# A change to a kernel

A Trainium2 kernel in raw Bass for eight cores. Each change is traced through the code before it is run; then its result is given, and at the end why.

## The inputs

From the reference program:

~~~python
kernel_name = 'mk_seq_postln_d1_jaxref_1024_fc5a3f'
def setup_inputs(seed: int = 0):
    np.random.seed(seed)
    _w = jnp.asarray
    def _L0_attn_setup():
        import jax, jax.numpy as jnp
        import numpy as np
        NUM_HEADS = 16
        key = jax.random.key(seed)
        ks = jax.random.split(key, 9)
        B, L, D = (8, 1024, 1024)
        H, dk, dv = (NUM_HEADS, 64, 64)
        s = 0.02
        return {'x': jax.random.normal(ks[0], (B, L, D), dtype=jnp.float32), 'Wq': jax.random.normal(ks[1], (D, H * dk), dtype=jnp.float32) * s, 'bq': jax.random.normal(ks[2], (H * dk,), dtype=jnp.float32) * s, 'Wk': jax.random.normal(ks[3], (D, H * dk), dtype=jnp.float32) * s, 'bk': jax.random.normal(ks[4], (H * dk,), dtype=jnp.float32) * s, 'Wv': jax.random.normal(ks[5], (D, H * dv), dtype=jnp.float32) * s, 'bv': jax.random.normal(ks[6], (H * dv,), dtype=jnp.float32) * s, 'Wo': jax.random.normal(ks[7], (H * dv, D), dtype=jnp.float32) * s, 'bo': jax.random.normal(ks[8], (D,), dtype=jnp.float32) * s}
    _L0_attn_in = _L0_attn_setup()
    def _L0_ffn_setup():
        import jax, jax.numpy as jnp
        import numpy as np
        EPS = 1e-05
        def _quantize(W):
            gamma = jnp.mean(jnp.abs(W))
            return jnp.clip(jnp.round(W / (gamma + EPS)), -1.0, 1.0)
        key = jax.random.key(seed)
        k_x, k_w1, k_b1, k_w2, k_b2 = jax.random.split(key, 5)
        n_embd = 1024
        d_ff = 4 * n_embd
        B, S = (4, 4096)
        bound1 = 1.0 / np.sqrt(n_embd)
        bound2 = 1.0 / np.sqrt(d_ff)
        x = jax.random.normal(k_x, (B, S, n_embd), dtype=jnp.float32)
        W1 = jax.random.uniform(k_w1, (d_ff, n_embd), jnp.float32, -bound1, bound1)
        b1 = jax.random.uniform(k_b1, (d_ff,), jnp.float32, -bound1, bound1)
        W2 = jax.random.uniform(k_w2, (n_embd, d_ff), jnp.float32, -bound2, bound2)
        b2 = jax.random.uniform(k_b2, (n_embd,), jnp.float32, -bound2, bound2)
        return {'x': x, 'W1': W1, 'b1': b1, 'W2': W2, 'b2': b2}
    _L0_ffn_in = _L0_ffn_setup()
    _d = {
        "L0_attn_x": _L0_attn_in["x"],
        "L0_attn_Wq": _L0_attn_in["Wq"],
        "L0_attn_bq": _L0_attn_in["bq"],
        "L0_attn_Wk": _L0_attn_in["Wk"],
        "L0_attn_bk": _L0_attn_in["bk"],
        "L0_attn_Wv": _L0_attn_in["Wv"],
        "L0_attn_bv": _L0_attn_in["bv"],
        "L0_attn_Wo": _L0_attn_in["Wo"],
        "L0_attn_bo": _L0_attn_in["bo"],
        "L0_ffn_W1": _L0_ffn_in["W1"],
        "L0_ffn_b1": _L0_ffn_in["b1"],
        "L0_ffn_W2": _L0_ffn_in["W2"],
        "L0_ffn_b2": _L0_ffn_in["b2"],
    }
    _x0 = _d["L0_attn_x"]
    _d["L0_attn_x"] = jax.random.normal(jax.random.fold_in(jax.random.key(seed), 1), (2, 8192, 1024), dtype=_x0.dtype)
    del _x0
    return _d
~~~

## The kernel

This version passes the check below. Parts that the changes do not touch are left out, as marked.

~~~python
import numpy as np
import concourse.bass as bass
import concourse.mybir as mybir
from concourse.bass_utils import run_bass_kernel_spmd
from contextlib import ExitStack
F32 = mybir.dt.float32
BF16 = mybir.dt.bfloat16
AF = mybir.ActivationFunctionType
ALU = mybir.AluOpType
AX = mybir.AxisListType
AP = bass.AP
NB = 4
NP = 8
STEPS = 64
HSTEPS = NP * STEPS
TOTAL = NB * HSTEPS
DRAIN = 3
PTR = 10
QR = 3
WR = 6
CR = 4
OR = 4
O_AT = 28
SOFT_SCALE = float(2.0 ** -10)
LN_EPS = 1e-5
QN = 4096 * 1024
RECS = 8
X_LAG = 30
NORM_LAG = 3
EARLY = 3
LN_GAP = 13
RATE = 3.22
EXP_SLOTS = 4.2
PAUSE = 8
def slots_of(group):
    return {"f2": 64, "s": 1}.get(group[0], 16)
def ffn_groups(h, first=0):
    return ([("o", h, t) for t in range(first, 4)] + [("f1", h, i) for i in range(16)]
            + [("f2", h, i) for i in range(4)])
PRO = ([("k", 0, m) for m in range(4)] + [("q", 0, 0)] + [("v", 0, f) for f in range(4)])
WSUM = {("v", 1, 3): ("s", 0, 0), ("q", 2, 1): ("s", 0, 1)}
ATT = ([("q", 0, m) for m in range(1, 4)] + [("k", h, m) for h in range(1, 4) for m in range(4)]
       + [("v", h, f) for h in range(1, 4) for f in range(4)]
       + [("q", h, m) for h in range(1, 4) for m in range(4)]
       + [g for h in range(3) for g in ffn_groups(h)] + [("o", NB - 1, t) for t in range(EARLY)])
ATT = [x for g in ATT for x in ([g, WSUM[g]] if g in WSUM else [g])]
E1 = 8
TAIL = ([("e1", NB - 1, i) for i in range(E1 // 2)] + [("o", NB - 1, 3)]
        + [("e1", NB - 1, i) for i in range(E1 // 2, E1)] + [("f1", NB - 1, i) for i in range(E1, 16)]
        + [("g1", NB - 1, i) for i in range(E1)] + [("f2", NB - 1, i) for i in range(4)])
HIDDEN = {"e1": (0, 384), "f1": (0, 512), "g1": (384, 512)}
GROUPS = PRO + ATT + TAIL
GIDX = {g: i for i, g in enumerate(GROUPS)}
NPRO, NATT = len(PRO), len(PRO) + len(ATT)
UNITS = [(p, g, (b + i) % 2, odd) for p in range(NB * NP) for b in range(16) for i in range(2)
         for g in (2 * b, 2 * b + 1) for odd in range(2)]
def value_count(p, g):
    return 64 * p + 4 * (g // 2) + 3 + g % 2
def is_switch(group, k):
    return k % 8 == 4 if group[0] == "f2" else k == 8
def plan():
    due, after = [0.0] * len(UNITS), TOTAL + 2.0
    for u in reversed(range(len(UNITS))):
        p, g, _, _ = UNITS[u]
        due[u] = min(STEPS * p + 2 * g + PTR - 2 + 0.67, after)
        after = due[u] - (2.3 if u % 128 == 0 else 0.34)
    rows, at, sums = [], {}, {}
    clock, last_exp, exp_before = 0.0, 0.0, 0.0
    u, value_free = 0, 0.0
    G, k, filler_free, filler_step = NPRO, 0, 0.0, 1
    credit = 0.0
    for s in range(TOTAL + DRAIN):
        row, kind = [], ""
        if s < TOTAL:
            clock = max(clock, exp_before + 0.5) + 1
            exp_before, last_exp = last_exp, max(last_exp, clock + 1.2) + EXP_SLOTS
            credit = min(credit + RATE, 4.5)
        else:
            credit = 99.0
        while credit >= 1:
            value = (u < len(UNITS) and s >= STEPS * UNITS[u][0] + 2 * UNITS[u][1] + 3 and clock >= value_free
                     and not (kind == "value" and u % 8 == 4))
            fill = s < TOTAL and G < NATT and s >= filler_step and clock >= filler_free
            if fill:
                switch = is_switch(GROUPS[G], k)
                if kind == "fill" and switch:
                    fill = False
                if k == slots_of(GROUPS[G]) - 1 and (clock < value_free or u % 128 > 120):
                    fill = False
            if value and (not fill or due[u] <= s + len(row) / 3):
                row.append(UNITS[u])
                kind = "value"
                u += 1
                if u % 128 == 0:
                    value_free = clock + 1 + PAUSE
                    sums[u // 128 - 1] = s
            elif fill:
                row.append(G)
                kind = "fill"
                at.setdefault(G, []).append(s)
                k += 1
                if k == slots_of(GROUPS[G]):
                    G, k, filler_free = G + 1, 0, clock + 1 + PAUSE
                    name, h, i = GROUPS[G]
                    if name == "o":
                        filler_step = HSTEPS * h + STEPS * (2 * i + 2) + O_AT
                        if h > 0:
                            filler_step = max(filler_step, at[GIDX["f2", h - 1, i // 2 * 2 + 1]][-1] + X_LAG)
# ... lines 109 to 117 left out
SLOTS, FILL_AT, SUMS_AT = plan()
ENDS = {FILL_AT[G][-1]: G for G in range(NPRO, NATT)}
SUMS_TAKEN = {s: p for p, s in SUMS_AT.items()}
NORM_OF = {next((t for t in range(s + NORM_LAG, s + NORM_LAG + 3) if t in SUMS_TAKEN), s + NORM_LAG): G
           for s, G in ENDS.items()}
def bank(G):
    if G < NPRO:
        return G % 3, G - 3
    if G < NATT:
        return 0, (G - 1 if G > NPRO else 6)
    i = G - NATT
    return i % 3, (G - 3 if i >= 3 else G - 1 if i == 0 else -1)
BY_ACT = {G for G in range(NATT, len(GROUPS)) if GROUPS[G][0] in HIDDEN}
TAKEN = {G: 2 * sum(1 for k in range(G) if (k in BY_ACT) == (G in BY_ACT)) for G in range(len(GROUPS))}
def side_plan():
    ends, taken = set(ENDS), set(SUMS_AT.values())
    norm, prep = {}, {}
    def is_free(s, long):
        near = (s - 1, s, s + 1, s + 2) if long else (s - 1, s, s + 1)
        return not (s in norm or any(n in ends or n in taken for n in near))
# ... lines 138 to 141 left out
                s += 1
            norm[s] = (p, k)
            s += 1
    s = 6
    for i in range(128):
        while not is_free(s, i >= 64) or i >= 64 and s + 1 in norm:
            s += 1
# ... lines 149 to 151 left out
NORM, PREP = side_plan()
NORMED = {p: s for s, (p, k) in NORM.items() if k == RECS + 1}
assert all(NORMED[NP * h + 2 * t + 1] < FILL_AT[GIDX["o", h, t]][0] for _, h, t in ATT if _ == "o")
QUANT_AT = {i - 64: s for s, i in PREP.items() if i >= 64}
SUMMED = {i // 32: s for s, i in PREP.items() if i in (31, 63)}
assert all(SUMMED[w] + 4 < FILL_AT[GIDX["s", 0, w]][0] < QUANT_AT[32 * w] for w in range(2))
CHUNKS = [c for G, (kind, h, i) in enumerate(GROUPS)
          for c in ([(G, i, True)] if kind in HIDDEN else
                    [(G, 16 + (i % 2) * 8 + k, k == 7) for k in range(8)] if kind == "f2" else [])]
CHUNK = {}
for number, (G, _, _) in enumerate(CHUNKS):
    CHUNK.setdefault(G, number)
CHUNK_INC = [sum(1 for _, _, last in CHUNKS[:c + 1] if not last) for c in range(len(CHUNKS))]
def chunk_use(c, last):
    at, i = FILL_AT[CHUNKS[c][0]], CHUNKS[c][1]
    return at[15 * last] if i < 16 else at[i % 8 * 8 + 7 * last]
assert all(QUANT_AT[2 * c + 1] + 10 < chunk_use(c, 0) for c in range(32))
STAGED = [g for g in PRO + ATT if g[0] == "q" or (g[0] in "kv" and g[1] >= 1)]
SIDX = {g: i for i, g in enumerate(STAGED)}
def staged_count(n, ring):
    return sum(32 if STAGED[k][0] == "q" else 16 for k in range(n + 1) if k % ring == n % ring)
SR = 3
KV_AT = 26
def build_nc():
    nc = bass.Bass("TRN2", target_bir_lowering=False)
    def dram(name, shape, dtype=F32, kind="ExternalInput"):
        return nc.dram_tensor(name, shape, dtype, kind=kind)
    xh = dram("x", [2048, 1024])
    xth = dram("xT", [NB, 128, 4096])
    wh = {k: dram(n, [128, 8192]) for k, n in (("q", "Wq"), ("k", "Wk"), ("v", "Wv"))}
# ... lines 182 to 192 left out
    def alloc(name, shape, dtype):
        at = off[0]
        nbytes = shape[-1] * (2 if dtype == BF16 else 4)
        off[0] = at + ((nbytes + 31) // 32) * 32
        assert off[0] <= 229344, f"sbuf overflow at {name}: {off[0]}"
        return nc.alloc_sbuf_tensor_at(name, shape, dtype, offset=at)
    K = alloc("K", [128, 4096], BF16)
    V = alloc("V", [128, 8192], BF16)
    Q = alloc("Q", [128, QR * 1024], BF16)
    PT = alloc("PT", [128, PTR * 1024], BF16)
# ... lines 203 to 226 left out
    W = {"k": alloc("Wk_sb", [128, 8192], BF16), "v": alloc("Wv_sb", [128, 8192], BF16)}
    C0 = off[0]
    W["q"] = alloc("Wq_sb", [128, 8192], BF16)
    xT = [alloc(f"xT{i}", [128, 4096], BF16) for i in range(3)]
    bk_bc = alloc("bk_bc", [128, 1024], F32)
    bq_bc = alloc("bq_bc", [128, 1024], F32)
    off[0] = A0
    Wo = alloc("Wo_sb", [128, 8192], BF16)
# ... lines 235 to 240 left out
    with ExitStack() as es:
        E = es.enter_context
        psS = E(nc.psum_tensor("psS", [128, 2048], F32))
        psO = E(nc.psum_tensor("psO", [128, 1024], F32))
        psF = E(nc.psum_tensor("psF", [128, 1024], F32))
        def sem(name):
            return E(nc.semaphore(name))
        sW = {k: sem(f"sW{k}") for k in "kqvo"}
        sXT = [sem(f"sXT{i}") for i in range(3)]
        sBias, sBias2 = sem("sBias"), sem("sBias2")
        sStg = [sem(f"sStg{i}") for i in range(SR)]
        sQ = [sem(f"sQ{i}") for i in range(QR)]
# ... lines 253 to 260 left out
        pS, pV, pF, pW, pX = sem("pS"), sem("pV"), sem("pF"), sem("pW"), sem("pX")
        pT = sem("pT")
        aExp, aEv = sem("aExp"), sem("aEv")
        vInit, vEv, vO, vRec, vMul = sem("vInit"), sem("vEv"), sem("vO"), sem("vRec"), sem("vMul")
# ... lines 265 to 267 left out
        blk = E(nc.Block())
        def out_banks(G):
            i = bank(G)[0]
            if i == 0:
                return psF[:, 0:512], psF[:, 512:1024]
            at = (i - 1) * 1024
            return psS[:, at:at + 512], psS[:, at + 512:at + 1024]
        @blk.gpsimd
        def _(e):
            def load_xt(h):
                e.dma_start(xT[h % 3][:, :], AP(xth, h * 524288, [[4096, 128], [1, 4096]])
                            ).then_inc(sXT[h % 3], 16)
            def load_w(k):
                e.dma_start(W[k][:, :], wh[k].ap()[:, :]).then_inc(sW[k], 16)
            e.memset(mhalf[:, :], -0.5).then_inc(gInit, 1)
            load_xt(0)
            load_w("k")
            load_w("q")
            load_w("v")
            load_xt(1)
            load_xt(2)
            def load_x1(h, t):
                if h > 0:
                    e.wait_ge(sY[t], 16 * h)
                e.dma_start(x1[:, t * 1024:t * 1024 + 1024],
                            AP(xh, (h * 512 + t * 128) * 1024, [[1024, 128], [1, 1024]])).then_inc(sX1[t], 16)
            def add_bo(h, t):
                e.wait_ge(sX1[t], 16 * (h + 1))
                e.tensor_tensor(x1[:, t * 1024:t * 1024 + 1024], x1[:, t * 1024:t * 1024 + 1024],
                                bo_bc[:, :], ALU.add).then_inc(gBo, 1)
            def add_b2(h, t):
                e.wait_ge(vLn1, 4 * h + t + 1)
                e.tensor_tensor(x1[:, t * 1024:t * 1024 + 1024], x1[:, t * 1024:t * 1024 + 1024],
                                b2_bc[:, :], ALU.add).then_inc(gB2, 1)
            def inverse_std(t, n):
                inverse[0] += 1
                e.wait_ge(vMv, inverse[0])
                if inverse[0] > 1:
                    e.wait_ge(gRstd, inverse[0] - 1)
                e.tensor_scalar(vareps[:, 0:n], AP(mv, 2 * t + 1, [[8, 128], [2, n]]), LN_EPS, None, ALU.add
                                ).then_inc(gVar, 1)
                e.wait_ge(gVar, inverse[0])
                e.tensor_tensor(rstd[:, t:t + n], vareps[:, 0:n], mhalf[:, 0:n], ALU.pow).then_inc(gRstd, 1)
# ... lines 311 to 313 left out
            for s in range(TOTAL):
# ... lines 315 to 318 left out
                if s in ENDS:
                    kind, h, i = GROUPS[ENDS[s]]
                    if (kind, h, i) == ("q", 0, 3):
                        e.wait_ge(pF, ENDS[s] + 1)
                        load_xt(3)
                    if kind == "v" and 4 * (h - 1) + i < 8:
                        m = 4 * (h - 1) + i
                        if m == 0:
                            e.wait_ge(pF, GIDX["k", 3, 3] + 1)
                        e.dma_start(Wo[:, m * 1024:m * 1024 + 1024],
                                    AP(woh, m * 131072, [[1024, 128], [1, 1024]])).then_inc(sW["o"], 16)
                    if kind == "q" and h == 1:
                        load_x1(0, i)
# ... lines 332 to 350 left out
        def _(e):
            e.dma_start(bk_bc[:, :], AP(bkh, 0, [[0, 128], [1, 1024]])).then_inc(sBias, 16)
            e.dma_start(bq_bc[:, :], AP(bqh, 0, [[0, 128], [1, 1024]])).then_inc(sBias, 16)
            e.dma_start(bvc[:, :], bvh.ap()[:, :]).then_inc(sBias, 16)
            e.dma_start(b1c[:, :], b1h.ap()[:, :]).then_inc(sBias, 16)
            def store_stage(G):
                kind, h, m = GROUPS[G]
                e.wait_ge(vEv, 2 * G + 2)
                n = SIDX[kind, h, m]
                at = (n % SR) * 1024
                if kind == "v":
                    e.dma_start(AP(vsh, (8 * h + 2 * m) * 65536, [[512, 128], [65536, 2], [1, 512]]),
                                stg[:, at:at + 1024]).then_inc(sStg[n % SR], 16)
                    return
                if kind == "k":
                    e.dma_start(AP(ksh, (4 * h + m) * 131072, [[1024, 128], [1, 1024]]),
                                stg[:, at:at + 1024]).then_inc(sStg[n % SR], 16)
                    return
                for par in range(2):
                    e.dma_start(AP(qsh, (8 * h + 2 * m + par) * 65536, [[1024, 64], [1, 1024]]),
                                stg[64 * par:64 * par + 64, at:at + 1024]).then_inc(sStg[n % SR], 16)
            def load_q(p):
                h, j = p // NP, p % NP
                n = SIDX["q", h, j // 2]
                e.wait_ge(sStg[n % SR], staged_count(n, SR))
                if p >= QR:
                    e.wait_ge(pS, STEPS * (p - QR + 1))
                for par in range(2):
                    e.dma_start(Q[64 * par:64 * par + 64, (p % QR) * 1024:(p % QR) * 1024 + 1024],
                                AP(qsh, (8 * h + j) * 65536, [[1024, 64], [1, 1024]])).then_inc(sQ[p % QR], 16)
# ... lines 381 to 394 left out
            def load_chunk(c):
# ... lines 396 to 401 left out
                else:
                    e.wait_ge(pF, GIDX["q", 3, 3] + 1)
                i = CHUNKS[c][1]
                if i < 16:
# ... lines 406 to 410 left out
            def prep_load(i):
                if i >= CR:
                    e.wait_ge(vPrep, i - CR + 1)
                src = w1h if i % 64 < 32 else w2h
                e.dma_start(Wch[:, (i % CR) * 1024:(i % CR) * 1024 + 1024],
                            AP(src, (i % 32) * 131072, [[1024, 128], [1, 1024]])
                            ).then_inc(sWch[i % CR], 16)
            def prep_store(i):
                e.wait_ge(vPrep, i + 1)
                dst = wq1h if i % 64 < 32 else wq2h
                e.dma_start(AP(dst, (i % 32) * 131072, [[1024, 128], [1, 1024]]),
                            qout[:, (i % OR) * 1024:(i % OR) * 1024 + 1024]).then_inc(sQw[i % OR], 16)
            def transpose_x1(h, t):
                e.wait_ge(vX1bf, 4 * h + t + 1)
                e.dma_start_transpose(AP(x1T, t * 128, [[4096, 128], [512, 8], [1, 128]]),
                                      x1bf[t % 2][:, :]).then_inc(sX1T[t % 2], 16)
            def store_y(h, t):
                e.wait_ge(vY, 4 * h + t + 1)
                e.dma_start(AP(yh, (h * 512 + t * 128) * 1024, [[1024, 128], [1, 1024]]),
                            x1[:, t * 1024:t * 1024 + 1024]).then_inc(sY[t], 16)
            store_stage(GIDX["q", 0, 0])
            load_q(0)
            load_q(1)
            e.wait_ge(pS, 1)
            e.dma_start(bo_bc[:, :], AP(boh, 0, [[0, 128], [1, 1024]])).then_inc(sBias2, 16)
            e.dma_start(b2_bc[:, :], AP(b2h, 0, [[0, 128], [1, 1024]])).then_inc(sBias2, 16)
            for i in range(CR):
                prep_load(i)
            chunk = 0
            for s in range(TOTAL):
                if s in ENDS:
                    G = ENDS[s]
# ... lines 443 to 482 left out
            for t in (2, 3):
                for half in range(2):
                    e.wait_ge(vY, 4 * NB - 1 + (t - 2) * 2 + half)
                    e.dma_start(AP(yh, ((NB - 1) * 512 + t * 128) * 1024 + half * 512, [[1024, 128], [1, 512]]),
                                x1[:, t * 1024 + half * 512:t * 1024 + half * 512 + 512]).then_inc(sY[t], 16)
            for t in range(4):
                e.wait_ge(sY[t], 16 * NB + (16 if t >= 2 else 0))
        @blk.tensor
        def _(e):
            def group_wait(G, second):
                prev = bank(G)[1]
                if prev >= 0:
                    e.wait_ge(aEv if prev in BY_ACT else vEv, TAKEN[prev] + 1 + second)
            def proj_operands(G, tile, kc, lo, hi):
                kind, h, i = GROUPS[G]
                w, x = W[kind], xT[h % 3]
                if kind == "v":
                    at = kc * 1024 + (2 * i + tile) * 128
                    return w[lo:hi, at:at + 128], x[lo:hi, kc * 512:kc * 512 + 512]
                at = kc * 1024 + tile * 512
                return x[lo:hi, kc * 512 + i * 128:kc * 512 + i * 128 + 128], w[lo:hi, at:at + 512]
            def out_operands(G, tile, m, lo, hi):
                t, at = GROUPS[G][2], m * 1024 + tile * 512
                return A2[lo:hi, m * 512 + t * 128:m * 512 + t * 128 + 128], Wo[lo:hi, at:at + 512]
            def ffn1_operands(G, tile, kc, lo, hi):
                first, end = HIDDEN[GROUPS[G][0]]
                at = tile * 1024 + kc * 128
                return (ring[CHUNK[G] % WR][lo:hi, at:at + 128],
                        x1T[lo:hi, kc * 512 + first:kc * 512 + end])
            def ffn2_operands(G, tile, oc, lo, hi):
                _, h, i = GROUPS[G]
                c = CHUNK[G] + oc // 4
                at = oc * 512 + (i // 2 * 2 + tile) * 128
                return hT[lo:hi, at:at + 128], ring[c % WR][lo:hi, (oc % 4) * 512:(oc % 4) * 512 + 512]
            def sum_operands(G, tile, kc, lo, hi):
                w = GROUPS[G][2]
                return ones[lo:hi, :], gacc[lo:hi, w:w + 1]
            OPERANDS = {"s": sum_operands, "k": proj_operands, "q": proj_operands, "v": proj_operands, "o": out_operands,
                        "e1": ffn1_operands, "f1": ffn1_operands, "g1": ffn1_operands, "f2": ffn2_operands}
            def group_inputs(G):
                kind, h, i = GROUPS[G]
                if kind in "kqv" and (i == 0 or G == NPRO):
                    e.wait_ge(sXT[h % 3], 16 * (h // 3 + 1))
                    e.wait_ge(sW[kind], 16)
                if kind == "s":
                    e.wait_ge(vGacc, i + 1)
                if kind == "o":
                    if i == 0:
                        e.wait_ge(sW["o"], 16 * 8)
                    e.wait_ge(vMul, 2 * (NP * h + 2 * i + 2))
                if kind in HIDDEN:
                    if i == 0 or (kind, h, i) == ("f1", NB - 1, E1):
                        e.wait_ge(sX1T[0], 32 * (h + 1))
                        e.wait_ge(sX1T[1], 32 * (h + 1) - (16 if kind == "e1" else 0))
                    c = CHUNK[G]
                    e.wait_ge(sRing[c % WR], 16 * (c // WR + 1))
                if kind == "f2" and i == 0:
                    e.wait_ge(aEv if G - 1 in BY_ACT else vEv, TAKEN[G - 1] + 2)
            def chunk_input(G, oc):
                c = CHUNK[G] + oc // 4
                e.wait_ge(sRing[c % WR], 16 * (c // WR + 1))
            switches = [0]
            def filler_slots(G):
                kind = GROUPS[G][0]
                n = slots_of(GROUPS[G])
                X, Y = out_banks(G)
                def one(tile, kc, upper, out):
                    lo = 64 * upper
                    st, mv_ = OPERANDS[kind](G, tile, kc, lo, lo + 64)
                    first = k == 0
                    return e.matmul(out[:, 0:1] if kind == "s" else out, st, mv_, start=first, stop=(k == n - 1), tile_position=(lo, 0))
# ... lines 554 to 582 left out
            def whole_group(G):
                kind = GROUPS[G][0]
                n = slots_of(GROUPS[G]) // 2
                X, Y = out_banks(G)
                group_inputs(G)
                for kc in range(n):
# ... lines 589 to 596 left out
                    if kc == n - 1:
                        mm.then_inc(pF, 1)
                    elif kind == "f2" and kc % 4 == 3:
                        mm.then_inc(pW, 1)
            def last_group(G):
                order = [(0, 0), (0, 1)] + [x for k in range(6) for x in ((0, k + 2), (1, k))] + [(1, 6), (1, 7)]
                X, Y = out_banks(G)
                group_inputs(G)
                for tile, c in order:
# ... lines 606 to 612 left out
                    if c == 7:
                        mm.then_inc(pF if tile else pT, 1)
                    elif tile == 1:
                        mm.then_inc(pW, 1)
            def filler():
                for G in range(NPRO, NATT):
                    yield from filler_slots(G)
            def scores(s):
                p, r = s // STEPS, s % STEPS
                h, g, half = p // NP, r // 2, r % 2
                if r == 0:
                    e.wait_ge(sQ[p % QR], 32 * (p // QR + 1))
                if p % NP == 0 and h >= 1 and r % 16 == 0:
                    e.wait_ge(sK[r // 16], 16 * h)
                if s == 0:
                    e.wait_ge(vEv, 2 * NPRO)
                at, q = (s % 2) * 1024, (p % QR) * 1024 + half * 512
                mm = e.matmul(psS[:, at:at + 512], K[0:64, g * 128:g * 128 + 128], Q[0:64, q:q + 512],
                              start=True, stop=True, tile_position=(0, 0))
                if s >= 2:
                    mm._wait_ge(aExp, s - 1)
                e.matmul(psS[:, at + 512:at + 1024], K[64:128, g * 128:g * 128 + 128], Q[64:128, q:q + 512],
                         start=True, stop=True, tile_position=(64, 0)).then_inc(pS, 1)
            side_now, done_units = [0], [0]
            def values(s, p, g, side, odd):
                h, m, fb, first = p // NP, g // 8, g % 8, side == g // 2 % 2
                if g == 0 and first and odd == 0 and p >= 1:
                    e.wait_ge(vO, p)
                if p % NP == 0 and h >= 1 and fb == 0 and first and odd == 0:
                    e.wait_ge(sV[m], 32 * h)
                if s >= TOTAL:
                    e.wait_ge(aExp, STEPS * p + 2 * g + 2)
                v = ((2 * m + odd) * 8 + fb) * 128
                def one(half, upper):
                    lo, at = 64 * upper, ((STEPS * p + 2 * g + half) % PTR) * 1024 + odd * 512
                    return e.matmul(psO[:, half * 512:half * 512 + 512], V[lo:lo + 64, v:v + 128],
                                    PT[lo:lo + 64, at:at + 512], start=(g == 0 and first and odd == 0),
                                    stop=(g == 31 and not first and odd == 1), tile_position=(lo, 0))
                mm = one(0, side)
                if side != side_now[0]:
                    mm._wait_ge(pV, done_units[0])
                    side_now[0] = side
                last = one(1, 1 - side)
                if odd == 1:
                    last.then_inc(pV, 1)
                    done_units[0] += 1
# ... lines 659 to 675 left out
        def _(e):
            e.wait_ge(vInit, 1)
            e.activation(warm[0:1, 8:16], warm[0:1, 0:8], AF.Exp)
            for s in range(TOTAL):
                if s >= PTR and s % 2 == 0:
                    e.wait_ge(pV, value_count((s - PTR) // STEPS, (s - PTR) % STEPS // 2))
                e.activation(PT[:, (s % PTR) * 1024:(s % PTR) * 1024 + 1024],
                             psS[:, (s % 2) * 1024:(s % 2) * 1024 + 1024], AF.Exp, scale=SOFT_SCALE
                             )._wait_ge(pS, s + 1).then_inc(aExp, 1)
            for G in range(NATT, len(GROUPS)):
                if G in BY_ACT:
                    kind, _, i = GROUPS[G]
                    first, end = HIDDEN[kind]
                    e.wait_ge(pF, G + 1)
                    for tile, ps in enumerate(out_banks(G)):
                        oc = 2 * i + tile
# ... lines 692 to 694 left out
        def _(e):
            own = [0]
            def done(ins):
                own[0] += 1
                ins.then_inc(vOwn, 1)
                e.wait_ge(vOwn, own[0])
            e.memset(warm[0:1, 0:8], 0.0).then_inc(vInit, 1)
            e.memset(ones[:, :], 1.0)
            e.memset(AP(V, 64, [[8192, 128], [128, 64], [1, 64]]), 1.0)
            def threshold(G, w):
                X, Y = out_banks(G)
                e.wait_ge(pF, G + 1)
                e.tensor_copy(gsum[:, w:w + 1], X[:, 0:1]).then_inc(vEv, 1)
                e.wait_ge(vEv, TAKEN[G] + 1)
                e.tensor_tensor(gsum[:, w:w + 1], Y[:, 0:1], gsum[:, w:w + 1], ALU.add).then_inc(vEv, 1)
                e.wait_ge(vEv, TAKEN[G] + 2)
                c1, c2 = 0.5 / QN, 0.5 * LN_EPS
                e.tensor_scalar(thr[:, 2 * w:2 * w + 1], gsum[:, w:w + 1], c1, c2, ALU.mult, ALU.add)
                done(e.tensor_scalar(thr[:, 2 * w + 1:2 * w + 2], gsum[:, w:w + 1], -c1, -c2, ALU.mult, ALU.add))
            def evacuate(G):
                kind, h, i = GROUPS[G]
                if kind == "s":
                    threshold(G, i)
                    return
                X, Y = out_banks(G)
                e.wait_ge(pF, G + 1)
                for tile, ps in enumerate((X, Y)):
                    if kind in "kqv":
                        n, at = SIDX.get((kind, h, i)), i * 1024 + tile * 512
                        if n is None:
                            dst = (K[:, at:at + 512] if kind == "k" else
                                   AP(V, (2 * i + tile) * 128, [[8192, 128], [1024, 8], [1, 64]]))
                        else:
                            if n >= SR and tile == 0:
                                e.wait_ge(sStg[n % SR], staged_count(n - SR, SR))
                            dst = stg[:, (n % SR) * 1024 + tile * 512:(n % SR) * 1024 + tile * 512 + 512]
                        if kind == "v":
                            ins = e.tensor_scalar(dst, ps, bvc[:, 2 * i + tile:2 * i + tile + 1], None, ALU.add)
                        else:
                            bias = bk_bc if kind == "k" else bq_bc
                            ins = e.tensor_tensor(dst, ps, bias[:, tile * 512:tile * 512 + 512], ALU.add)
                    elif kind == "o":
                        if tile == 0:
                            e.wait_ge(gBo, 4 * h + i + 1)
                        at = i * 1024 + tile * 512
                        ins = e.tensor_tensor(x1[:, at:at + 512], ps, x1[:, at:at + 512], ALU.add)
                    elif kind == "f1":
                        oc = 2 * i + tile
                        ins = e.tensor_scalar(hT[:, oc * 512:oc * 512 + 512], ps, b1c[:, oc:oc + 1], 0.0,
                                              ALU.add, ALU.max)
                    else:
                        t = i // 2 * 2 + tile
                        if i % 2 == 0:
                            e.wait_ge(gB2, 4 * h + t + 1)
                        at = t * 1024 + (i % 2) * 512
                        ins = e.tensor_tensor(x1[:, at:at + 512], ps, x1[:, at:at + 512], ALU.add)
                    ins.then_inc(vEv, 1)
                if kind == "o":
                    half_moments(G, i, 0)
                    half_moments(G, i, 1)
                    moments((i,))
                if kind == "f2":
                    half_moments(G, i // 2 * 2, i % 2)
                    half_moments(G, i // 2 * 2 + 1, i % 2)
                    if i % 2 == 1:
                        moments((i - 1, i))
            def half_moments(G, t, half):
                e.wait_ge(vEv, TAKEN[G] + 1 + (half if GROUPS[G][0] == "o" else t % 2))
                if half == 0 and moved[0] > 0:
                    e.wait_ge(vMv, moved[0])
                at = t * 1024 + half * 512
                e.bn_stats(stats[:, t * 12 + half * 6:t * 12 + half * 6 + 6], x1[:, at:at + 512]).then_inc(vSt, 1)
                halves[0] += 1
            def moments(tiles):
                e.wait_ge(vSt, halves[0])
                for t in tiles:
                    ins = e.bn_aggr(mv[:, 2 * t:2 * t + 2], stats[:, t * 12:t * 12 + 12])
                ins.then_inc(vMv, 1)
                moved[0] += 1
                e.wait_ge(vMv, moved[0])
            moved, halves, normed = [0], [0], [0]
            def norm1(h, t):
                normed[0] += 1
                e.wait_ge(gRstd, normed[0])
                k = 2 * h + t // 2
                if k >= 1:
                    e.wait_ge(sX1T[t % 2], 16 * k)
                x = x1[:, t * 1024:t * 1024 + 1024]
                e.tensor_scalar(x1bf[t % 2][:, :], x, mv[:, 2 * t:2 * t + 1], rstd[:, t:t + 1],
                                ALU.subtract, ALU.mult).then_inc(vX1bf, 1)
                e.wait_ge(vX1bf, 4 * h + t + 1)
                e.tensor_scalar(x, x, mv[:, 2 * t:2 * t + 1], rstd[:, t:t + 1],
                                ALU.subtract, ALU.mult).then_inc(vLn1, 1)
            def norm2(h, t):
                if t % 2 == 0:
                    normed[0] += 1
                e.wait_ge(gRstd, normed[0])
                x = x1[:, t * 1024:t * 1024 + 1024]
                e.tensor_scalar(x, x, mv[:, 2 * t:2 * t + 1], rstd[:, t:t + 1],
                                ALU.subtract, ALU.mult).then_inc(vY, 1)
            def normalize(G):
                kind, h, i = GROUPS[G]
                if kind == "o":
                    norm1(h, i)
                elif kind == "f2" and i % 2 == 1:
                    norm2(h, i - 1)
                    norm2(h, i)
# ... lines 802 to 820 left out
            def take_sums(p):
                e.wait_ge(pV, STEPS * (p + 1))
                if p >= 1:
                    e.wait_ge(vMul, 2 * p)
                e.tensor_copy(o_sb[:, 0:512], psO[:, 0:512])
                e.tensor_copy(o_sb[:, 512:1024], psO[:, 512:1024]).then_inc(vO, 1)
            def invert(p, k):
                last = p == NB * NP - 1
                if k == 0:
                    e.wait_ge(pV if last else vO, 64 * (p + 1) if last else p + 1)
                if last and k == 0:
                    e.wait_ge(vMul, 2 * p)
                c = k * (1024 // RECS)
                sums = psO if last else o_sb
                e.reciprocal(rec[:, c:c + 1024 // RECS], sums[64:128, c:c + 1024 // RECS]).then_inc(vRec, 1)
            def divide(p, par):
                if par == 0:
                    e.wait_ge(vRec, RECS * (p + 1))
                e.tensor_tensor(AP(A2, par * 64 * 4096 + (p % NP) * 64, [[4096, 64], [512, 8], [1, 64]]),
                                AP(psO if p == NB * NP - 1 else o_sb, par, [[1024, 64], [2, 8], [16, 64]]),
                                AP(rec, par, [[1024, 64], [2, 8], [16, 64]]), ALU.mult).then_inc(vMul, 1)
            def normalize_queries(p, k):
                if k < RECS:
                    invert(p, k)
                else:
                    divide(p, k - RECS)
# ... lines 847 to 870 left out
            G = len(GROUPS) - 1
            for t, ps, ready, count in ((2, out_banks(G)[0], pT, 1), (3, out_banks(G)[1], pF, G + 1)):
                at = t * 1024 + 512
                e.wait_ge(ready, count)
                e.tensor_tensor(x1[:, at:at + 512], ps, x1[:, at:at + 512], ALU.add).then_inc(vEv, 1)
                half_moments(G, t, 1)
                moments((t,))
# ... lines 878 to 884 left out
ENDS_OF = {GROUPS[G]: s for s, G in ENDS.items()}
def kernel(L0_attn_x, L0_attn_Wq, L0_attn_bq, L0_attn_Wk, L0_attn_bk,
           L0_attn_Wv, L0_attn_bv, L0_attn_Wo, L0_attn_bo,
           L0_ffn_W1, L0_ffn_b1, L0_ffn_W2, L0_ffn_b2):
    def f32(a):
        return np.ascontiguousarray(np.asarray(a, dtype=np.float32))
    def rows(w):
        return f32(f32(w).reshape(8, 128, 1024).transpose(1, 0, 2).reshape(128, 8192))
    x = f32(L0_attn_x).reshape(16384, 1024)
    com = dict(
        Wq=rows(L0_attn_Wq), Wk=rows(L0_attn_Wk), Wv=rows(L0_attn_Wv), Wo=f32(f32(L0_attn_Wo).reshape(8, 128, 1024)),
        bq=f32(L0_attn_bq), bk=f32(L0_attn_bk), bo=f32(L0_attn_bo), b2=f32(L0_ffn_b2),
        bv=f32(f32(L0_attn_bv).reshape(8, 128).T), b1=f32(f32(L0_ffn_b1).reshape(32, 128).T),
        W1=f32(f32(L0_ffn_W1).reshape(32, 128, 8, 128).transpose(0, 3, 2, 1).reshape(32, 128, 1024)),
# ... lines 899 to 910 left out
~~~

## The check

Each version is built for the chip and then run in the instruction-level simulator with its race detector on. The run must end, and the outputs must be finite and agree with the reference within bounds. A version can fail by a data race, a semaphore race, a deadlock, NaN or inf, wrong values, a read of memory that it has not written, or a refusal by the build. The simulator fills memory that was never written with NaN and refuses most reads of bytes that still belong to an earlier tile.

## Change 1, to the kernel above

~~~diff
--- before.py
+++ after.py
@@ -1,3 +1,4 @@
+import math
 import numpy as np
 import concourse.bass as bass
 import concourse.mybir as mybir
@@ -29,17 +30,21 @@
 NORM_LAG = 3
 EARLY = 3
 LN_GAP = 13
-RATE = 3.22
+URGENT_RATE = 4.0
+RATE = 3.26
 EXP_SLOTS = 4.2
+PREP_AT = 30
 PAUSE = 8
 def slots_of(group):
     return {"f2": 64, "s": 1}.get(group[0], 16)
 def ffn_groups(h, first=0):
     return ([("o", h, t) for t in range(first, 4)] + [("f1", h, i) for i in range(16)]
             + [("f2", h, i) for i in range(4)])
-PRO = ([("k", 0, m) for m in range(4)] + [("q", 0, 0)] + [("v", 0, f) for f in range(4)])
+PRO = [("q", 0, 0), ("v", 0, 0), ("kh", 0, 0), ("kh", 0, 1)]
+URGENT = [("v", 0, 1), ("kh", 0, 2), ("kh", 0, 3), ("v", 0, 2), ("v", 0, 3)]
+LANDED = {("v", 0, 1): 2, ("kh", 0, 2): 11, ("v", 0, 2): 15, ("v", 0, 3): 20}
 WSUM = {("v", 1, 3): ("s", 0, 0), ("q", 2, 1): ("s", 0, 1)}
-ATT = ([("q", 0, m) for m in range(1, 4)] + [("k", h, m) for h in range(1, 4) for m in range(4)]
+ATT = (URGENT + [("q", 0, m) for m in range(1, 4)] + [("k", h, m) for h in range(1, 4) for m in range(4)]
        + [("v", h, f) for h in range(1, 4) for f in range(4)]
        + [("q", h, m) for h in range(1, 4) for m in range(4)]
        + [g for h in range(3) for g in ffn_groups(h)] + [("o", NB - 1, t) for t in range(EARLY)])
@@ -54,6 +59,8 @@
 NPRO, NATT = len(PRO), len(PRO) + len(ATT)
 UNITS = [(p, g, (b + i) % 2, odd) for p in range(NB * NP) for b in range(16) for i in range(2)
          for g in (2 * b, 2 * b + 1) for odd in range(2)]
+def key_chunk(p, g):
+    return (g % 4, g // 4) if p == 0 else (g // 8, g % 8)
 def value_count(p, g):
     return 64 * p + 4 * (g // 2) + 3 + g % 2
 def is_switch(group, k):
@@ -67,19 +74,23 @@
     rows, at, sums = [], {}, {}
     clock, last_exp, exp_before = 0.0, 0.0, 0.0
     u, value_free = 0, 0.0
-    G, k, filler_free, filler_step = NPRO, 0, 0.0, 1
-    credit = 0.0
+    G, k, filler_free, filler_step = NPRO, 0, 0.0, LANDED[GROUPS[NPRO]]
+    taken = {GIDX["v", 0, 0]: 0.0}
+    credit, since = 0.0, 0
     for s in range(TOTAL + DRAIN):
-        row, kind = [], ""
+        row, kind, since = [], "", since + 1
         if s < TOTAL:
             clock = max(clock, exp_before + 0.5) + 1
             exp_before, last_exp = last_exp, max(last_exp, clock + 1.2) + EXP_SLOTS
-            credit = min(credit + RATE, 4.5)
+            assert s < STEPS // 2 or GIDX["kh", 0, 3] in taken and clock >= taken[GIDX["kh", 0, 3]]
+            credit = min(credit + (URGENT_RATE if GROUPS[G] in URGENT else RATE), 4.5)
         else:
             credit = 99.0
         while credit >= 1:
             value = (u < len(UNITS) and s >= STEPS * UNITS[u][0] + 2 * UNITS[u][1] + 3 and clock >= value_free
-                     and not (kind == "value" and u % 8 == 4))
+                     and not (u % 8 == 4 and since == 0))
+            if value and UNITS[u][0] == 0:
+                value = clock >= taken.get(GIDX["v", 0, key_chunk(0, UNITS[u][1])[1] // 2], math.inf)
             fill = s < TOTAL and G < NATT and s >= filler_step and clock >= filler_free
             if fill:
                 switch = is_switch(GROUPS[G], k)
@@ -87,21 +98,24 @@
                     fill = False
                 if k == slots_of(GROUPS[G]) - 1 and (clock < value_free or u % 128 > 120):
                     fill = False
-            if value and (not fill or due[u] <= s + len(row) / 3):
+            late = 1.0 if u % 8 == 4 and since < 2 else 0.0
+            if value and (not fill or due[u] + late <= s + len(row) / 3):
                 row.append(UNITS[u])
-                kind = "value"
+                kind, since = "value", 0
                 u += 1
                 if u % 128 == 0:
                     value_free = clock + 1 + PAUSE
                     sums[u // 128 - 1] = s
             elif fill:
                 row.append(G)
-                kind = "fill"
+                kind, since = "fill", since + 1
                 at.setdefault(G, []).append(s)
                 k += 1
                 if k == slots_of(GROUPS[G]):
-                    G, k, filler_free = G + 1, 0, clock + 1 + PAUSE
+                    taken[G] = clock + 1 + PAUSE
+                    G, k, filler_free = G + 1, 0, taken[G]
                     name, h, i = GROUPS[G]
+                    filler_step = max(filler_step, LANDED.get(GROUPS[G], 0))
                     if name == "o":
                         filler_step = HSTEPS * h + STEPS * (2 * i + 2) + O_AT
                         if h > 0:
@@ -124,7 +138,7 @@
     if G < NPRO:
         return G % 3, G - 3
     if G < NATT:
-        return 0, (G - 1 if G > NPRO else 6)
+        return 0, G - 1
     i = G - NATT
     return i % 3, (G - 3 if i >= 3 else G - 1 if i == 0 else -1)
 BY_ACT = {G for G in range(NATT, len(GROUPS)) if GROUPS[G][0] in HIDDEN}
@@ -142,7 +156,7 @@
                 s += 1
             norm[s] = (p, k)
             s += 1
-    s = 6
+    s = PREP_AT
     for i in range(128):
         while not is_free(s, i >= 64) or i >= 64 and s + 1 in norm:
             s += 1
@@ -166,7 +180,7 @@
     at, i = FILL_AT[CHUNKS[c][0]], CHUNKS[c][1]
     return at[15 * last] if i < 16 else at[i % 8 * 8 + 7 * last]
 assert all(QUANT_AT[2 * c + 1] + 10 < chunk_use(c, 0) for c in range(32))
-STAGED = [g for g in PRO + ATT if g[0] == "q" or (g[0] in "kv" and g[1] >= 1)]
+STAGED = [g for g in ATT if g[0] == "q" or (g[0] in "kv" and g[1] >= 1)]
 SIDX = {g: i for i, g in enumerate(STAGED)}
 def staged_count(n, ring):
     return sum(32 if STAGED[k][0] == "q" else 16 for k in range(n + 1) if k % ring == n % ring)
@@ -245,7 +259,8 @@
         psF = E(nc.psum_tensor("psF", [128, 1024], F32))
         def sem(name):
             return E(nc.semaphore(name))
-        sW = {k: sem(f"sW{k}") for k in "kqvo"}
+        sW = {k: sem(f"sW{k}") for k in "qo"}
+        sWk, sWv = [sem(f"sWk{i}") for i in range(2)], [sem(f"sWv{i}") for i in range(4)]
         sXT = [sem(f"sXT{i}") for i in range(3)]
         sBias, sBias2 = sem("sBias"), sem("sBias2")
         sStg = [sem(f"sStg{i}") for i in range(SR)]
@@ -277,13 +292,17 @@
             def load_xt(h):
                 e.dma_start(xT[h % 3][:, :], AP(xth, h * 524288, [[4096, 128], [1, 4096]])
                             ).then_inc(sXT[h % 3], 16)
-            def load_w(k):
-                e.dma_start(W[k][:, :], wh[k].ap()[:, :]).then_inc(sW[k], 16)
+            def load_cols(k, first, n, landed):
+                e.dma_start(W[k][:, first:first + n], AP(wh[k], first, [[8192, 128], [1, n]])).then_inc(landed, 16)
             e.memset(mhalf[:, :], -0.5).then_inc(gInit, 1)
             load_xt(0)
-            load_w("k")
-            load_w("q")
-            load_w("v")
+            load_cols("q", 0, 8192, sW["q"])
+            load_cols("v", 0, 2048, sWv[0])
+            load_cols("k", 0, 4096, sWk[0])
+            load_cols("v", 2048, 2048, sWv[1])
+            load_cols("k", 4096, 4096, sWk[1])
+            load_cols("v", 4096, 2048, sWv[2])
+            load_cols("v", 6144, 2048, sWv[3])
             load_xt(1)
             load_xt(2)
             def load_x1(h, t):
@@ -321,7 +340,7 @@
                     if (kind, h, i) == ("q", 0, 3):
                         e.wait_ge(pF, ENDS[s] + 1)
                         load_xt(3)
-                    if kind == "v" and 4 * (h - 1) + i < 8:
+                    if kind == "v" and h >= 1 and 4 * (h - 1) + i < 8:
                         m = 4 * (h - 1) + i
                         if m == 0:
                             e.wait_ge(pF, GIDX["k", 3, 3] + 1)
@@ -428,10 +447,7 @@
                 e.wait_ge(vY, 4 * h + t + 1)
                 e.dma_start(AP(yh, (h * 512 + t * 128) * 1024, [[1024, 128], [1, 1024]]),
                             x1[:, t * 1024:t * 1024 + 1024]).then_inc(sY[t], 16)
-            store_stage(GIDX["q", 0, 0])
-            load_q(0)
-            load_q(1)
-            e.wait_ge(pS, 1)
+            e.wait_ge(pS, PREP_AT - 6)
             e.dma_start(bo_bc[:, :], AP(boh, 0, [[0, 128], [1, 1024]])).then_inc(sBias2, 16)
             e.dma_start(b2_bc[:, :], AP(b2h, 0, [[0, 128], [1, 1024]])).then_inc(sBias2, 16)
             for i in range(CR):
@@ -495,12 +511,13 @@
                     e.wait_ge(aEv if prev in BY_ACT else vEv, TAKEN[prev] + 1 + second)
             def proj_operands(G, tile, kc, lo, hi):
                 kind, h, i = GROUPS[G]
-                w, x = W[kind], xT[h % 3]
+                w, x = W[kind[0]], xT[h % 3]
                 if kind == "v":
-                    at = kc * 1024 + (2 * i + tile) * 128
+                    at = i * 2048 + kc * 256 + tile * 128
                     return w[lo:hi, at:at + 128], x[lo:hi, kc * 512:kc * 512 + 512]
-                at = kc * 1024 + tile * 512
-                return x[lo:hi, kc * 512 + i * 128:kc * 512 + i * 128 + 128], w[lo:hi, at:at + 512]
+                half, m = (i // 2, i % 2 * 2 + tile) if kind == "kh" else (tile, i)
+                at = half * 4096 + kc * 512
+                return x[lo:hi, kc * 512 + m * 128:kc * 512 + m * 128 + 128], w[lo:hi, at:at + 512]
             def out_operands(G, tile, m, lo, hi):
                 t, at = GROUPS[G][2], m * 1024 + tile * 512
                 return A2[lo:hi, m * 512 + t * 128:m * 512 + t * 128 + 128], Wo[lo:hi, at:at + 512]
@@ -517,13 +534,18 @@
             def sum_operands(G, tile, kc, lo, hi):
                 w = GROUPS[G][2]
                 return ones[lo:hi, :], gacc[lo:hi, w:w + 1]
-            OPERANDS = {"s": sum_operands, "k": proj_operands, "q": proj_operands, "v": proj_operands, "o": out_operands,
+            OPERANDS = {"s": sum_operands, "k": proj_operands, "kh": proj_operands, "q": proj_operands, "v": proj_operands, "o": out_operands,
                         "e1": ffn1_operands, "f1": ffn1_operands, "g1": ffn1_operands, "f2": ffn2_operands}
             def group_inputs(G):
                 kind, h, i = GROUPS[G]
-                if kind in "kqv" and (i == 0 or G == NPRO):
+                if kind in "kqv" and i == 0:
                     e.wait_ge(sXT[h % 3], 16 * (h // 3 + 1))
-                    e.wait_ge(sW[kind], 16)
+                if kind == "q" and G == 0:
+                    e.wait_ge(sW["q"], 16)
+                if kind == "kh" and i % 2 == 0:
+                    e.wait_ge(sWk[i // 2], 16)
+                if kind == "v" and h == 0:
+                    e.wait_ge(sWv[i], 16)
                 if kind == "s":
                     e.wait_ge(vGacc, i + 1)
                 if kind == "o":
@@ -620,22 +642,29 @@
             def scores(s):
                 p, r = s // STEPS, s % STEPS
                 h, g, half = p // NP, r // 2, r % 2
-                if r == 0:
-                    e.wait_ge(sQ[p % QR], 32 * (p // QR + 1))
+                if r == 0 and p >= 2:
+                    e.wait_ge(sQ[p % QR], 32 * (p // QR + (p % QR == 2)))
                 if p % NP == 0 and h >= 1 and r % 16 == 0:
                     e.wait_ge(sK[r // 16], 16 * h)
-                if s == 0:
-                    e.wait_ge(vEv, 2 * NPRO)
+                if s in (0, 4):
+                    e.wait_ge(vEv, TAKEN[GIDX["kh", 0, s // 4]] + 2)
+                if s == STEPS // 2:
+                    e.wait_ge(vEv, TAKEN[GIDX["kh", 0, 3]] + 2)
+                m, fb = key_chunk(p, g)
+                k = m * 1024 + fb * 128
                 at, q = (s % 2) * 1024, (p % QR) * 1024 + half * 512
-                mm = e.matmul(psS[:, at:at + 512], K[0:64, g * 128:g * 128 + 128], Q[0:64, q:q + 512],
+                mm = e.matmul(psS[:, at:at + 512], K[0:64, k:k + 128], Q[0:64, q:q + 512],
                               start=True, stop=True, tile_position=(0, 0))
                 if s >= 2:
                     mm._wait_ge(aExp, s - 1)
-                e.matmul(psS[:, at + 512:at + 1024], K[64:128, g * 128:g * 128 + 128], Q[64:128, q:q + 512],
+                e.matmul(psS[:, at + 512:at + 1024], K[64:128, k:k + 128], Q[64:128, q:q + 512],
                          start=True, stop=True, tile_position=(64, 0)).then_inc(pS, 1)
             side_now, done_units = [0], [0]
             def values(s, p, g, side, odd):
-                h, m, fb, first = p // NP, g // 8, g % 8, side == g // 2 % 2
+                h, first = p // NP, side == g // 2 % 2
+                m, fb = key_chunk(p, g)
+                if p == 0 and g % 8 == 0 and first and odd == 0:
+                    e.wait_ge(vEv, TAKEN[GIDX["v", 0, g // 8]] + 2)
                 if g == 0 and first and odd == 0 and p >= 1:
                     e.wait_ge(vO, p)
                 if p % NP == 0 and h >= 1 and fb == 0 and first and odd == 0:
@@ -711,15 +740,30 @@
                 c1, c2 = 0.5 / QN, 0.5 * LN_EPS
                 e.tensor_scalar(thr[:, 2 * w:2 * w + 1], gsum[:, w:w + 1], c1, c2, ALU.mult, ALU.add)
                 done(e.tensor_scalar(thr[:, 2 * w + 1:2 * w + 2], gsum[:, w:w + 1], -c1, -c2, ALU.mult, ALU.add))
+            def first_queries(G):
+                e.wait_ge(pF, G + 1)
+                for tile, ps in enumerate(out_banks(G)):
+                    for p in range(2):
+                        lo, at = 64 * p, p * 1024 + tile * 512
+                        for half in (0, 64):
+                            ins = e.tensor_tensor(Q[half:half + 64, at:at + 512], ps[lo:lo + 64, :],
+                                                  bq_bc[lo:lo + 64, tile * 512:tile * 512 + 512], ALU.add)
+                    ins.then_inc(vEv, 1)
             def evacuate(G):
                 kind, h, i = GROUPS[G]
                 if kind == "s":
                     threshold(G, i)
                     return
+                if G == 0:
+                    first_queries(G)
+                    return
                 X, Y = out_banks(G)
                 e.wait_ge(pF, G + 1)
                 for tile, ps in enumerate((X, Y)):
-                    if kind in "kqv":
+                    if kind == "kh":
+                        at = (i % 2 * 2 + tile) * 1024 + i // 2 * 512
+                        ins = e.tensor_tensor(K[:, at:at + 512], ps, bk_bc[:, i // 2 * 512:i // 2 * 512 + 512], ALU.add)
+                    elif kind in "kqv":
                         n, at = SIDX.get((kind, h, i)), i * 1024 + tile * 512
                         if n is None:
                             dst = (K[:, at:at + 512] if kind == "k" else
@@ -888,11 +932,11 @@
            L0_ffn_W1, L0_ffn_b1, L0_ffn_W2, L0_ffn_b2):
     def f32(a):
         return np.ascontiguousarray(np.asarray(a, dtype=np.float32))
-    def rows(w):
-        return f32(f32(w).reshape(8, 128, 1024).transpose(1, 0, 2).reshape(128, 8192))
+    def blocks(w, n):
+        return f32(f32(w).reshape(8, 128, n, 1024 // n).transpose(1, 2, 0, 3).reshape(128, 8192))
     x = f32(L0_attn_x).reshape(16384, 1024)
     com = dict(
-        Wq=rows(L0_attn_Wq), Wk=rows(L0_attn_Wk), Wv=rows(L0_attn_Wv), Wo=f32(f32(L0_attn_Wo).reshape(8, 128, 1024)),
+        Wq=blocks(L0_attn_Wq, 2), Wk=blocks(L0_attn_Wk, 2), Wv=blocks(L0_attn_Wv, 4), Wo=f32(f32(L0_attn_Wo).reshape(8, 128, 1024)),
         bq=f32(L0_attn_bq), bk=f32(L0_attn_bk), bo=f32(L0_attn_bo), b2=f32(L0_ffn_b2),
         bv=f32(f32(L0_attn_bv).reshape(8, 128).T), b1=f32(f32(L0_ffn_b1).reshape(32, 128).T),
         W1=f32(f32(L0_ffn_W1).reshape(32, 128, 8, 128).transpose(0, 3, 2, 1).reshape(32, 128, 1024)),
~~~

### Trace

1. Inventory, in diff order.
- Constants: `URGENT_RATE`, `RATE`, `PREP_AT`.
- Groups: PRO shrinks to q00, v00, kh0, kh1. URGENT fillers v01, kh2, kh3, v02, v03 lead ATT.
- Plan: `key_chunk` reorders the keys of p = 0, and `plan` gains `taken`, `since`, `late` and an assert.
- `bank`: the predecessor of group NPRO becomes G-1. Preparation starts at 30.
- STAGED drops q00.
- Semaphores: sWk[2] and sWv[4] replace two entries of sW.
- DMA: weight loads are split by columns, and `load_q(0)` and `load_q(1)` go.
- PE: operand offsets, input waits, sQ counts, and key and value waits change.
- Vector: `first_queries` and the "kh" evacuation are new.
- Host: `blocks` replaces `rows`.

2. Do the weight layouts match their readers? `blocks(w, 2)` gives [128, 2, 8, 512], so an element sits at half*4096 + kc*512, which is `at = half * 4096 + kc * 512`. `blocks(w, 4)` gives [128, 4, 8, 256], read as `i * 2048 + kc * 256 + tile * 128`. For v group 3, tile 1, kc 7 this is 6144+1792+128 = 8064, ending at 8192. Later "k" and "q" groups take half = tile, m = i, so their output columns are as before. The layouts agree.

3. Does each weight read wait for its own load? q00 waits `sW["q"]` and `sXT[0]`. v0i waits `sWv[i]`, where `load_cols("v", 2048*i, 2048, ...)` lands exactly that block. kh0 waits `sWk[0]` and kh2 waits `sWk[1]`; kh1 and kh3 follow them on the PE queue. The PE sequencer has already passed these waits when k and v groups of h >= 1 come. "kh" is not a substring of "kqv", so it skips the xT wait, but G = 0 performed it. Each semaphore has one DMA, so 16 means all landed, as the Trainium skill's DMA page requires.

4. PSUM banks in the prologue: G0 uses psF, G1 psS[0:1024], G2 psS[1024:2048], and G3 psF after G0. G3 waits vEv >= TAKEN[0]+1 = 1, then 2. Could G3 overwrite psF while `first_queries` still reads? The increment sits on the fourth operation of a tile. The Trainium skill's PSUM page calls the VectorE queue strict FIFO, and its TensorE page repeats strict FIFO for that engine. The increment is attached to the last reader, so both PSUM halves are released correctly.
Group 4 then has `G - 1` = 3, also in psF: waits 7 and 8. Scores 0 waits TAKEN[2]+2 = 6, so G1 and G2 have left psS before scores 0 and 1 write there.

5. `first_queries` operands: input ps[lo:lo+64] in PSUM, input bq_bc[lo:lo+64] in SBUF, output Q[half:half+64] in bf16 SBUF. Is a start shift of 64 partitions legal? Inputs share their start, only one is in PSUM, and the output starts at 0 or 64; `divide` already writes partition 64 from operands at 0. The Vector page's hang needs an instruction with two SBUF tensor inputs in different quadrants, and this has one SBUF tensor.
Values: the old store put rows 64*par of group m at head 2m+par, and `load_q` copied 64 rows to both halves. New code gives p = 0 rows 0..63 and p = 1 rows 64..127, each in both halves, at p*1024 + tile*512. It is the same data.
The wait on sBias before the first evacuation is not among the printed lines. The order of bias use changed from bk to bq; all four loads share sBias.

6. sQ counts: p = 2 has 32*(0+1) = 32, the first load of slot 2. p = 3 has 32*(1+0) = 32, the first load of slot 0. p = 5 has 32*2. p = 31, slot 1, has 32*10: loads for p = 4, 7, ..., 31 are ten. The last one fits too. `load_q(3)` overwrites slot 0 after pS >= 64, when all scores of p = 0 have completed, and those followed the vEv wait for Q. The calls of `load_q` for p >= 2 lie in omitted lines.

7. Keys for p = 0: g = 0, 1 map to m = 0, 1 with fb 0, written by kh0. g = 2 comes at s = 4 and needs m = 2, written by kh1; `if s in (0, 4)` waits 6 and 8. g = 15 is m 3, fb 3, still half 0. g = 16 at s = 32 is fb 4, half 1, and waits kh3, whose count covers kh2. kh writes `(i % 2 * 2 + tile) * 1024 + i // 2 * 512`, bias columns of the same half. From p = 1 the old order returns, and by then K is complete.

8. Values for p = 0: v group j writes fb 2j and 2j+1 in every 1024 block; `key_chunk(0, g)` gives fb = g//4, so group g//8. The wait is emitted at g%8 == 0, first, odd 0. For g = 8, b = 4, i = 0, side 0: it is the first unit of its block. g = 24, b = 12, likewise. Waits are for v00 (4), then v01, v02, v03. Softmax sums do not depend on key order, and V and K use the same (m, fb). The PSUM start flag still belongs to g = 0, first, odd 0. The ones memset precedes evacuation on the same engine.

9. Could the new PE waits deadlock? A value unit of p = 0 needs `clock >= taken[...]`, and for a filler group `taken` is set only after the group's last slot was placed, while v00 is in the prologue, so a wait never precedes its producer on PE. The assert places kh3 before s = 32. Exp s waits values of s-10, so units g = 16 must be placed near step 40. A rough pace of 4 slots a step, with two for values when due, puts v01 near 6, kh2 near 16, kh3 near 22, v02 near 30, v03 near 36. v03 is needed near 56, so there is slack. The clock's row cost is in omitted lines of `plan`.

10. Does preparation block evacuation? Sync waits pS >= 24 before its loop; vector reaches preparation no earlier than step 30. Scores up to 24 need q00, kh0 and kh1, values need v00 and v01, all evacuated earlier. No cycle appears there. Delaying preparation by 24 steps also meets the module asserts on SUMMED and QUANT_AT; five extra groups push the sum fillers later as well.

11. Relaxed row order: the side switch occurs at u%8 == 4, and `mm._wait_ge(pV, done_units[0])` still orders it. The changed `since` test affects stall time only, so the row-tile collision named on the PSUM page stays closed.

12. ENDS now contains v0i and kh. The gpsimd loop gets `h >= 1`, preventing Wo loads at m = -3. Whether sync calls `store_stage` on v0i depends on an omitted condition; v0i is absent from SIDX, so a test on kind alone would raise KeyError. xT[0] is reloaded after q03, which follows all URGENT groups. Staged counts all derive from STAGED and shift together.

13. Weighing: no printed line yields a fault. Remaining exposure is the hidden store condition, the hidden bias wait, and the planner's asserts. The riskiest new access is the p = 0 read of K's second half at s = 32, closed by `e.wait_ge(vEv, TAKEN[GIDX["kh", 0, 3]] + 2)`. The forecast is a pass.

Verdict before the run: it passes the check (chance of passing: 83 in 100).

### Result

The version passed the check. It also gave the right result on a Trainium2 chip.

## Why change 1 passed

A near version failed with a semaphore race:

~~~text
SemaphoreRace: PE (I-1574) waits for semaphore $102 sWv >= 16, which can be met by Pool (I-95) (incremented it to 16) and also by Pool (I-100) (incremented it to 64): on hardware the wait may pass after either.
~~~

From that version to this one:

~~~diff
--- before.py
+++ after.py
@@ -260,5 +260,6 @@
         def sem(name):
             return E(nc.semaphore(name))
-        sW = {k: sem(f"sW{k}") for k in "kqvo"}
+        sW = {k: sem(f"sW{k}") for k in "qo"}
+        sWk, sWv = [sem(f"sWk{i}") for i in range(2)], [sem(f"sWv{i}") for i in range(4)]
         sXT = [sem(f"sXT{i}") for i in range(3)]
         sBias, sBias2 = sem("sBias"), sem("sBias2")
@@ -292,15 +293,15 @@
                 e.dma_start(xT[h % 3][:, :], AP(xth, h * 524288, [[4096, 128], [1, 4096]])
                             ).then_inc(sXT[h % 3], 16)
-            def load_cols(k, first, n):
-                e.dma_start(W[k][:, first:first + n], AP(wh[k], first, [[8192, 128], [1, n]])).then_inc(sW[k], 16)
+            def load_cols(k, first, n, landed):
+                e.dma_start(W[k][:, first:first + n], AP(wh[k], first, [[8192, 128], [1, n]])).then_inc(landed, 16)
             e.memset(mhalf[:, :], -0.5).then_inc(gInit, 1)
             load_xt(0)
-            load_cols("q", 0, 8192)
-            load_cols("v", 0, 2048)
-            load_cols("k", 0, 4096)
-            load_cols("v", 2048, 2048)
-            load_cols("k", 4096, 4096)
-            load_cols("v", 4096, 2048)
-            load_cols("v", 6144, 2048)
+            load_cols("q", 0, 8192, sW["q"])
+            load_cols("v", 0, 2048, sWv[0])
+            load_cols("k", 0, 4096, sWk[0])
+            load_cols("v", 2048, 2048, sWv[1])
+            load_cols("k", 4096, 4096, sWk[1])
+            load_cols("v", 4096, 2048, sWv[2])
+            load_cols("v", 6144, 2048, sWv[3])
             load_xt(1)
             load_xt(2)
@@ -543,7 +544,7 @@
                     e.wait_ge(sW["q"], 16)
                 if kind == "kh" and i % 2 == 0:
-                    e.wait_ge(sW["k"], 16 * (i // 2 + 1))
+                    e.wait_ge(sWk[i // 2], 16)
                 if kind == "v" and h == 0:
-                    e.wait_ge(sW["v"], 16 * (i + 1))
+                    e.wait_ge(sWv[i], 16)
                 if kind == "s":
                     e.wait_ge(vGacc, i + 1)
@@ -742,8 +743,7 @@
             def first_queries(G):
                 e.wait_ge(pF, G + 1)
-                for p in range(2):
-                    lo = 64 * p
-                    for tile, ps in enumerate(out_banks(G)):
-                        at = p * 1024 + tile * 512
+                for tile, ps in enumerate(out_banks(G)):
+                    for p in range(2):
+                        lo, at = 64 * p, p * 1024 + tile * 512
                         for half in (0, 64):
                             ins = e.tensor_tensor(Q[half:half + 64, at:at + 512], ps[lo:lo + 64, :],
~~~

The easiest place to break was the split of the weight loads into column blocks. Pool now issues four loads of Wv and two of Wk, interleaved, with no wait between them. The Trainium skill's DMA page says that two DMAs in flight sharing one semaphore can meet a count before the earlier one has fully landed, since the later one's engine completions fill it.

The near version did that. `load_cols` ended in `.then_inc(sW[k], 16)` and PE waited `sW["v"], 16 * (i + 1)`. The message names the wait `sWv >= 16`, met by one Pool DMA that raises it to 16 and by another that raises it to 64: likely the first and the fourth column load of Wv. The matmul of v00 could then read columns that had not landed.

This version gives each load its own semaphore, `sWk, sWv = [sem(f"sWk{i}") for i in range(2)], [sem(f"sWv{i}") for i in range(4)]`, and waits `e.wait_ge(sWv[i], 16)` and `e.wait_ge(sWk[i // 2], 16)`. One DMA feeds each, so 16 has one meaning. The rule comes from the message and from the skill page alike.

The reordered loops of `first_queries` also differ; they make the first `vEv` increment follow the last reader of the first bank, but the near version had the old order and its message does not speak of it, so the shown runs do not judge that order.

The trace in hindsight. The forecast was right. Step 3 decided it: "Each semaphore has one DMA, so 16 means all landed", exactly what the near version lacked. Step 4 also covered the tile-outer order of `first_queries`. One step is false: step 11 says "The changed `since` test affects stall time only"; that test, with `late`, gates which units and fillers go into each row, so it can change SLOTS, FILL_AT and SUMS_AT. Order stays safe by the `_wait_ge(pV, done_units[0])` it quotes. The result settles its doubts: the bias wait in step 5, the `load_q` calls in step 6 and the `store_stage` condition in step 12, all on left-out lines, and the asserts in steps 9 and 10, which are printed but depend on left-out lines of `plan` and `side_plan`. The rough pace in step 9 was an estimate. The chip run also gave the right result.

To carry over. When one load is split into several DMAs in flight together and a consumer waits for each part, check that each part has its own semaphore; rising thresholds on a shared one do not show which part landed.
